# Expert-tile phase: every engine's static trip count replaced by a run-time tile count with guarded steps

A Trainium2 kernel in raw Bass, reviewed for correctness before it was run.

## The reference

~~~python
import numpy as np
import jax
import jax.numpy as jnp
def _softmax(x, axis=-1):
    return jax.nn.softmax(x, axis=axis)
def _gelu(x):
    return jax.nn.gelu(x, approximate=True)
def _silu(x):
    return jax.nn.silu(x)
def _sigmoid(x):
    return jax.nn.sigmoid(x)
def _layernorm(x, axis=-1, eps=1e-05):
    m = jnp.mean(x, axis=axis, keepdims=True)
    v = jnp.var(x, axis=axis, keepdims=True)
    return (x - m) / jnp.sqrt(v + eps)
def _scatter_add(tgt, idx, src, axis=0):
    return tgt.at[idx].add(src)
def _segment_sum(src, seg, n):
    return jax.ops.segment_sum(src, seg, n)
kernel_name = 'mk_lm_tower_d1_tok_ids1024_r4_7cb979'
def setup_inputs(seed: int=0):
    np.random.seed(seed)
    _w = jnp.asarray
    def _rec_inputs():
        import jax
        import jax.numpy as jnp
        _rk = jax.random.key(seed)
        x = jax.random.randint(jax.random.fold_in(_rk, 1), (32, 128), 0, 200, jnp.int32)
        return x
    x = _rec_inputs()
    def _L0_tok_setup():
        import jax, jax.numpy as jnp
        import numpy as np
        NUM_LEVELS = 32
        SCALE = 0.15
        OPEN_TOKENS = jnp.array([40, 91, 123], dtype=jnp.int32)
        CLOSE_TOKENS = jnp.array([41, 93, 125], dtype=jnp.int32)
        def _compute_levels(token_ids, num_levels):
            is_open = (token_ids[..., None] == OPEN_TOKENS).any(-1)
            is_close = (token_ids[..., None] == CLOSE_TOKENS).any(-1)
            delta = is_open.astype(jnp.int32) - is_close.astype(jnp.int32)
            def step(lvl, d):
                lvl = jnp.clip(lvl + d, 0, num_levels - 1)
                return (lvl, lvl)
            init = jnp.zeros(token_ids.shape[0], dtype=jnp.int32)
            _, levels = jax.lax.scan(step, init, delta.T)
            return levels.T
        key = jax.random.key(seed)
        k1, k2 = jax.random.split(key)
        token_ids = jax.random.randint(k1, (8, 2048), 0, 200, dtype=jnp.int32)
        level_emb = jax.random.normal(k2, (NUM_LEVELS, 256), dtype=jnp.float32)
        return {'token_ids': token_ids, 'level_emb': level_emb}
    _L0_tok_all = _L0_tok_setup()
    _L0_tok_in = {k: v for k, v in _L0_tok_all.items() if k in ('level_emb',)}
    del _L0_tok_all
    def _L0_attn_setup():
        import jax, jax.numpy as jnp
        import numpy as np
        HIDDEN = 256
        STATE = 16
        BATCH = 4
        SEQ = 512
        LN_EPS = 1e-05
        def _selective_scan(x_ssm, dt, A, Bm, Cm):
            Bsz, L, D = x_ssm.shape
            N = A.shape[1]
            def step(h, inp):
                xt, dtt, bt, ct = inp
                dA = jnp.exp(A[None] * dtt[..., None])
                dB = dtt[..., None] * bt[:, None, :]
                h = dA * h + dB * xt[..., None]
                y = jnp.sum(h * ct[:, None, :], axis=-1)
                return (h, y)
            h0 = jnp.zeros((Bsz, D, N), x_ssm.dtype)
            xs = (jnp.swapaxes(x_ssm, 0, 1), jnp.swapaxes(dt, 0, 1), jnp.swapaxes(Bm, 0, 1), jnp.swapaxes(Cm, 0, 1))
            _, ys = jax.lax.scan(step, h0, xs)
            return jnp.swapaxes(ys, 0, 1)
        key = jax.random.key(seed)
        ks = jax.random.split(key, 16)
        D, N = (HIDDEN, STATE)
        s = 0.02
        return {'x': jax.random.normal(ks[0], (BATCH, SEQ, D), dtype=jnp.float32), 'w_in': jax.random.normal(ks[1], (2 * D, D), dtype=jnp.float32) * s, 'b_in': jnp.zeros((2 * D,), jnp.float32), 'w_dt': jax.random.normal(ks[2], (D, D), dtype=jnp.float32) * s, 'b_dt': jnp.zeros((D,), jnp.float32), 'A_log': jax.random.normal(ks[3], (D, N), dtype=jnp.float32), 'w_B': jax.random.normal(ks[4], (N, D), dtype=jnp.float32) * s, 'b_B': jnp.zeros((N,), jnp.float32), 'w_C': jax.random.normal(ks[5], (N, D), dtype=jnp.float32) * s, 'b_C': jnp.zeros((N,), jnp.float32), 'D': jnp.ones((D,), jnp.float32), 'w_out': jax.random.normal(ks[6], (D, D), dtype=jnp.float32) * s, 'b_out': jnp.zeros((D,), jnp.float32), 'gamma': jnp.ones((D,), jnp.float32), 'beta': jnp.zeros((D,), jnp.float32)}
    _L0_attn_all = _L0_attn_setup()
    _L0_attn_in = {k: v for k, v in _L0_attn_all.items() if k in ('w_in', 'b_in', 'w_dt', 'b_dt', 'A_log', 'w_B', 'b_B', 'w_C', 'b_C', 'D', 'w_out', 'b_out', 'gamma', 'beta')}
    del _L0_attn_all
    def _L0_ffn_setup():
        import jax, jax.numpy as jnp
        import numpy as np
        HID, FFN, E, K = (256, 1024, 8, 2)
        CAP_FACTOR = 1.25
        key = jax.random.key(seed)
        k1, k2, k3, k4 = jax.random.split(key, 4)
        B, T = (4, 512)
        x = jax.random.normal(k1, (B, T, HID), dtype=jnp.float32)
        router_w = jax.random.normal(k2, (E, HID), dtype=jnp.float32) * 0.02
        w1 = jax.random.normal(k3, (E, HID, FFN), dtype=jnp.float32) * 0.02
        w2 = jax.random.normal(k4, (E, FFN, HID), dtype=jnp.float32) * 0.02
        return {'x': x, 'router_w': router_w, 'w1': w1, 'w2': w2}
    _L0_ffn_all = _L0_ffn_setup()
    _L0_ffn_in = {k: v for k, v in _L0_ffn_all.items() if k in ('router_w', 'w1', 'w2')}
    del _L0_ffn_all
    return {'x': x, 'L0_tok_level_emb': _L0_tok_in['level_emb'], 'L0_attn_w_in': _L0_attn_in['w_in'], 'L0_attn_b_in': _L0_attn_in['b_in'], 'L0_attn_w_dt': _L0_attn_in['w_dt'], 'L0_attn_b_dt': _L0_attn_in['b_dt'], 'L0_attn_A_log': _L0_attn_in['A_log'], 'L0_attn_w_B': _L0_attn_in['w_B'], 'L0_attn_b_B': _L0_attn_in['b_B'], 'L0_attn_w_C': _L0_attn_in['w_C'], 'L0_attn_b_C': _L0_attn_in['b_C'], 'L0_attn_D': _L0_attn_in['D'], 'L0_attn_w_out': _L0_attn_in['w_out'], 'L0_attn_b_out': _L0_attn_in['b_out'], 'L0_attn_gamma': _L0_attn_in['gamma'], 'L0_attn_beta': _L0_attn_in['beta'], 'L0_ffn_router_w': _L0_ffn_in['router_w'], 'L0_ffn_w1': _L0_ffn_in['w1'], 'L0_ffn_w2': _L0_ffn_in['w2']}
def reference(x, L0_tok_level_emb, L0_attn_w_in, L0_attn_b_in, L0_attn_w_dt, L0_attn_b_dt, L0_attn_A_log, L0_attn_w_B, L0_attn_b_B, L0_attn_w_C, L0_attn_b_C, L0_attn_D, L0_attn_w_out, L0_attn_b_out, L0_attn_gamma, L0_attn_beta, L0_ffn_router_w, L0_ffn_w1, L0_ffn_w2):
    import jax
    import jax.numpy as jnp
    def _L0_tok_ref(token_ids, level_emb):
        import jax, jax.numpy as jnp
        import numpy as np
        NUM_LEVELS = 32
        SCALE = 0.15
        OPEN_TOKENS = jnp.array([40, 91, 123], dtype=jnp.int32)
        CLOSE_TOKENS = jnp.array([41, 93, 125], dtype=jnp.int32)
        def _compute_levels(token_ids, num_levels):
            is_open = (token_ids[..., None] == OPEN_TOKENS).any(-1)
            is_close = (token_ids[..., None] == CLOSE_TOKENS).any(-1)
            delta = is_open.astype(jnp.int32) - is_close.astype(jnp.int32)
            def step(lvl, d):
                lvl = jnp.clip(lvl + d, 0, num_levels - 1)
                return (lvl, lvl)
            init = jnp.zeros(token_ids.shape[0], dtype=jnp.int32)
            _, levels = jax.lax.scan(step, init, delta.T)
            return levels.T
        levels = _compute_levels(token_ids, NUM_LEVELS)
        hierarchy_pos = level_emb[levels]
        return hierarchy_pos * SCALE
    def _L0_attn_ref(x, w_in, b_in, w_dt, b_dt, A_log, w_B, b_B, w_C, b_C, D, w_out, b_out, gamma, beta):
        import jax, jax.numpy as jnp
        import numpy as np
        HIDDEN = 256
        STATE = 16
        BATCH = 4
        SEQ = 512
        LN_EPS = 1e-05
        def _selective_scan(x_ssm, dt, A, Bm, Cm):
            Bsz, L, D = x_ssm.shape
            N = A.shape[1]
            def step(h, inp):
                xt, dtt, bt, ct = inp
                dA = jnp.exp(A[None] * dtt[..., None])
                dB = dtt[..., None] * bt[:, None, :]
                h = dA * h + dB * xt[..., None]
                y = jnp.sum(h * ct[:, None, :], axis=-1)
                return (h, y)
            h0 = jnp.zeros((Bsz, D, N), x_ssm.dtype)
            xs = (jnp.swapaxes(x_ssm, 0, 1), jnp.swapaxes(dt, 0, 1), jnp.swapaxes(Bm, 0, 1), jnp.swapaxes(Cm, 0, 1))
            _, ys = jax.lax.scan(step, h0, xs)
            return jnp.swapaxes(ys, 0, 1)
        residual = x
        xz = x @ w_in.T + b_in
        x_ssm, z = jnp.split(xz, 2, axis=-1)
        z = jax.nn.silu(z)
        dt = jax.nn.softplus(x_ssm @ w_dt.T + b_dt)
        Bm = x_ssm @ w_B.T + b_B
        Cm = x_ssm @ w_C.T + b_C
        A = -jnp.exp(A_log)
        y = _selective_scan(x_ssm, dt, A, Bm, Cm)
        y = y + D[None, None, :] * x_ssm
        y = y * z
        y = y @ w_out.T + b_out
        pre = y + residual
        mu = jnp.mean(pre, axis=-1, keepdims=True)
        var = jnp.mean(jnp.square(pre - mu), axis=-1, keepdims=True)
        return (pre - mu) * jax.lax.rsqrt(var + LN_EPS) * gamma + beta
    def _L0_ffn_ref(x, router_w, w1, w2):
        import jax, jax.numpy as jnp
        import numpy as np
        HID, FFN, E, K = (256, 1024, 8, 2)
        CAP_FACTOR = 1.25
        B, T, H = x.shape
        N = B * T
        x_flat = x.reshape(N, H)
        C = max(1, int(CAP_FACTOR * N / E * K))
        logits = x_flat @ router_w.T
        probs = jax.nn.softmax(logits, axis=-1)
        top_v, top_i = jax.lax.top_k(probs, K)
        top_v = top_v / jnp.sum(top_v, axis=-1, keepdims=True)
        out = jnp.zeros_like(x_flat)
        for k in range(K):
            eid = top_i[:, k]
            gate = top_v[:, k]
            onehot = jax.nn.one_hot(eid, E, dtype=jnp.int32)
            pos = jnp.take_along_axis(jnp.cumsum(onehot, axis=0), eid[:, None], axis=1)[:, 0] - 1
            keep = pos < C
            slot = jnp.where(keep, eid * C + pos, E * C)
            buf = jnp.zeros((E * C + 1, H), dtype=x.dtype).at[slot].add(x_flat * keep[:, None].astype(x.dtype))
            expert_in = buf[:E * C].reshape(E, C, H)
            h = jax.nn.gelu(jnp.einsum('ech,ehf->ecf', expert_in, w1), approximate=False)
            y = jnp.einsum('ecf,efh->ech', h, w2)
            tok = y.reshape(E * C, H)[jnp.minimum(slot, E * C - 1)]
            out = out + tok * (gate * keep.astype(x.dtype))[:, None]
        return out.reshape(B, T, H)
    h = _L0_tok_ref(x, L0_tok_level_emb)
    h = h + _L0_attn_ref(_layernorm(h, axis=-1), L0_attn_w_in, L0_attn_b_in, L0_attn_w_dt, L0_attn_b_dt, L0_attn_A_log, L0_attn_w_B, L0_attn_b_B, L0_attn_w_C, L0_attn_b_C, L0_attn_D, L0_attn_w_out, L0_attn_b_out, L0_attn_gamma, L0_attn_beta)
    h = h + _L0_ffn_ref(_layernorm(h, axis=-1), L0_ffn_router_w, L0_ffn_w1, L0_ffn_w2)
    return h
_drawn_inputs = setup_inputs
def setup_inputs(seed=0):
    import zlib
    import numpy as np
    out = dict(_drawn_inputs(seed))
    spreads = {'L0_attn_b_in': (0.0, 0.792),
     'L0_attn_b_dt': (0.0, 0.8),
     'L0_attn_b_B': (0.0, 0.8),
     'L0_attn_b_C': (0.0, 0.8),
     'L0_attn_D': (1.0, 0.6),
     'L0_attn_b_out': (0.0, 0.8),
     'L0_attn_gamma': (1.0, 0.2),
     'L0_attn_beta': (0.0, 0.1)}
    factors = {'L0_attn_w_dt': 8.0, 'L0_attn_A_log': 8.0, 'L0_attn_w_B': 5.002, 'L0_attn_w_C': 8.0}
    for name, (base, spread) in spreads.items():
        noise = np.random.default_rng([zlib.crc32(name.encode()), seed]).standard_normal(out[name].shape)
        drawn = base * np.exp(spread * noise) if base else spread * noise
        out[name] = jnp.asarray(drawn.astype(out[name].dtype))
    for name, factor in factors.items():
        out[name] = (out[name] * factor).astype(out[name].dtype)
    return out
~~~

## The kernel before

This version passed the check below.

Parts that the change does not touch are left out, as marked.

~~~python
import concourse.bass as bass
from concourse import mybir
from contextlib import ExitStack
BATCH, SEQ = 32, 128
NTOK = BATCH * SEQ
LEVELS = 32
HID = 256
STATE = 16
FFN = 1024
EXPERTS = 8
TOPK = 2
CAP = max(1, int(1.25 * NTOK / EXPERTS * TOPK))
TOK_SCALE = 0.15
EPS = 1e-5
P = 128
GCH = P // STATE
GROUPS = HID // GCH
CHUNK = 512
NCHUNK = NTOK // CHUNK
TILES = CHUNK // P
COPIES = 3 * LEVELS
TT = 256
REGION = TOPK * CAP
DUMMY_ROW = EXPERTS * REGION
FTILES = (TOPK * NTOK + EXPERTS * (TT - 1)) // TT
NROWS = DUMMY_ROW + TT
XW = HID + EXPERTS + 1
INIT_PARTS = 9
DROP = 1.0e6
X_UP = 16.0
W_UP = 64.0
H_UP = 16.0
# ... lines 33 to 39 left out
def program(nc, x_tok, level_emb, w_inT, b_in, w_dtT, b_dt, a_log, w_BT, b_B, w_CT, b_C, d_skip,
            w_outT, b_out, gamma, beta, router_wT, w1, w2, out):
    f32, bf16, f16, i32 = mybir.dt.float32, mybir.dt.bfloat16, mybir.dt.float16, mybir.dt.int32
    ALU, ACT, AX = mybir.AluOpType, mybir.ActivationFunctionType, mybir.AxisListType
    ctx = ExitStack()
    with ctx:
        def sb(name, shape, dt=f32):
            return ctx.enter_context(nc.sbuf_tensor(name, shape, dt))
        def ps(name, shape, dt=f32):
            return ctx.enter_context(nc.psum_tensor(name, shape, dt))
        def sem(name):
            return ctx.enter_context(nc.semaphore(name))
        level_dram = nc.dram_tensor("level_scratch", [BATCH, SEQ], f32, kind="Internal").ap()
        rows_dram = nc.dram_tensor("dispatch_rows", [NROWS, XW], f32, kind="Internal").ap()
        WSEC = 2 * FFN
# ... lines 55 to 59 left out
        T_N = HID * STATE
# ... lines 61 to 67 left out
        def part(phase, n, dt=f32):
            words = n if dt in (f32, i32) else n // 2
            at = used[phase]
            used[phase] += words
# ... lines 72 to 74 left out
        TA, TB, TC, TZ, TDX, TRB, THB = 0, T_N, 2 * T_N, 2 * T_N + P, 2 * T_N + P + HID, 2 * T_N + P + 2 * HID, 2 * T_N + P + 3 * HID
        NTAB = 2 * T_N + P + 4 * HID
        SMALL = NTAB - TC
        table = part(0, NTAB, bf16)[0:COPIES, :]
        onehot = part(0, NTOK, bf16)[0:COPIES, :]
        HRING, ARING = 16, 4
# ... lines 81 to 85 left out
        PIECE = FFN // 2
        PIECES = 8
        stage = part(0, 2 * PIECE)
        FR = 3
# ... lines 90 to 139 left out
        NP = HID + 2 * STATE
# ... lines 141 to 151 left out
        lev = weights[:, 1 * 4 * WSEC:2 * 4 * WSEC].bitcast(f32)[0:BATCH, 10 * HID:10 * HID + 12 * SEQ]
        x_int = lev[:, 0:SEQ].bitcast(i32)
        x_f = lev[:, SEQ:2 * SEQ]
        acc = [lev[:, 2 * SEQ:3 * SEQ], lev[:, 3 * SEQ:4 * SEQ]]
        sc0, sc1, sc_o = lev[:, 4 * SEQ:6 * SEQ], lev[:, 6 * SEQ:8 * SEQ], lev[:, 8 * SEQ:10 * SEQ]
        lev_c = lev[:, 10 * SEQ:11 * SEQ]
        NE = EXPERTS
        lg = sb("lg", [P, TILES, NE])
        lg2 = sb("lg2", [P, TILES, NE])
        eq = sb("eq", [P, TILES, NE])
        cs = sb("cs", [P, TILES * NE])
        top = sb("top", [P, 3, TILES])
        hot = sb("hot", [P, TILES, 2, NE], bf16)
        dif = sb("dif", [P, TILES, NE])
        seen = sb("seen", [P, TILES + 1, 2 * NE])
        counts = sb("counts", [P, 2, TILES * 2 * NE])
        pos = sb("pos", [P, TILES, 2, NE])
        kept = sb("kept", [P, TILES, 2, NE])
        slot = sb("slot", [P, TILES, NE])
        mul1 = sb("mul1", [P, TILES, 2, NE])
        mul2 = sb("mul2", [P, TILES, 2, NE])
        red1 = sb("red1", [P, TILES, 2])
        red2 = sb("red2", [P, TILES, 2])
        drop = sb("drop", [P, TILES, 2])
        slot_i = sb("slot_i", [P, TILES, 2], i32)
        NT10 = REGION // TT
        FT = FTILES + 1
        thr = sb("thr", [1, NT10])
        tile_no = sb("tile_no", [1, FT])
        one8 = sb("one8", [1, NE])
        stage_at = [0]
        def row(n):
            at = stage_at[0]
            stage_at[0] += n
            assert stage_at[0] <= 2 * PIECE
            return stage[0:1, at:at + n]
        le = row(FT * NE).rearrange("p (i e) -> p i e", e=NE)
        le2 = row(FT * NE).rearrange("p (i e) -> p i e", e=NE)
        gt = row(NE * NT10).rearrange("p (e k) -> p e k", e=NE)
        cnt, n8, nt, ntc = row(2 * NE), row(NE), row(NE), row(NE)
        ex, bel, rw1, rw2 = row(FT), row(FT), row(FT), row(FT)
        tile_expert = sb("tile_expert", [1, FT], i32)
        tile_row = sb("tile_row", [1, FT], i32)
        tgate = [part(1, 2) for k in range(FR)]
        gate = [part(1, 2) for k in range(FR)]
        tok_i = [part(1, 2, i32) for k in range(FR)]
        bank = [ps(f"bank{k}", [P, CHUNK]) for k in range(4)]
        misc = ps("misc", [P, CHUNK])
        xbank, bbank = bank[0:2], bank[2:4] + [misc]
        ybank = ps("ybank", [P, CHUNK])
        pre = ps("pre", [P, TILES * HID])
        logit_ps = pre[:, 0:TILES * NE].rearrange("p (j e) -> p j e", e=NE)
        cnt_ps = pre[:, 64:192].rearrange("p (k f) -> p k f", k=2)
        xTp16 = misc[:, :].bitcast(f16).rearrange("p (l c t) -> p l c t", l=2, c=2)
        yb = [ybank, pre[:, 0:CHUNK], pre[:, CHUNK:2 * CHUNK]]
        ld_tok, ld_emb, ld_w, ld_p, ld_a, ld_d, ld_g = [sem(f"ld_{k}") for k in ("tok", "emb", "w", "p", "a", "d", "g")]
        consts = sem("consts")
        consts2 = sem("consts2")
        rows_init = sem("rows_init")
        vstep = sem("vstep")
        lev_out, lev_back = sem("lev_out"), sem("lev_back")
        p_var, p_std, p_x0, p_x0T, p_x0Ts, p_xz, p_xzs, p_xsT, p_xsTs, p_dbc, p_abs, p_exp = [
            sem(f"p_{k}") for k in ("var", "std", "x0", "x0T", "x0Ts", "xz", "xzs", "xsT", "xsTs", "dbc", "abs", "exp")]
        p_zc, p_ez, p_eA, p_arg, p_v, p_hi, p_r, p_mid, p_tab, p_hot = [
            sem(f"p_{k}") for k in ("zc", "ez", "eA", "arg", "v", "hi", "r", "mid", "tab", "hot")]
        x_ready, x_copied, b_ready, scan_done = sem("x_ready"), sem("x_copied"), sem("b_ready"), sem("scan_done")
        mul_v, mul_p, sum_done, v_done = sem("mul_v"), sem("mul_p"), sem("sum_done"), sem("v_done")
        pre_ready, hb_ready, var1, std1, t1_ready, h_ready = [
            sem(k) for k in ("pre_ready", "hb_ready", "var1", "std1", "t1_ready", "h_ready")]
# ... lines 221 to 225 left out
        w_hi, w_lo = sem("w_hi"), sem("w_lo")
        tiles_ready, scan_phase_over = sem("tiles_ready"), sem("scan_phase_over")
        f_in = [sem(f"f_in{k}") for k in range(FR)]
        f_tp, f_xT, f_h, f_g, f_hi, f_lo, f_y, f_tg, f_gate, f_meta, f_ys, f_out = [
            sem(f"f_{k}") for k in ("tp", "xT", "h", "g", "hi", "lo", "y", "tg", "gate", "meta", "ys", "out")]
        XPER = GROUPS + 4
        def xpos(q):
            return q if q < 4 else (q + 2 if q < 18 else q + 3)
        C_POS, Z_POS = 4, (20, 35)
        VEC_MULS = [q for q in range(GROUPS) if q % 4 == 3]
        POOL_MULS = [q for q in range(GROUPS) if q not in VEC_MULS]
        def muls_before(group_list, q):
            return sum(1 for k in group_list if k < q)
        S_GATE, S_STATS1, S_GAMMA, S_H = (21, 5), (10, 11, 12, 12), 13, 17
        S_STATS2, S_NORM2, S_LOW, S_CHOOSE, S_PLACE = 19, 22, 27, 30, 36
        A_STD1, A_STD2, A_NORM2, A_HIGH, A_TURNED = 16, 23, 25, 27, (28, 30)
        T_PROJECT, T_BASE, T_TURN, T_LOGITS, T_COUNT = (7, 9, 10, 11), 17, (27, 29), (29, 31), 36
        P_SEND = 11
        T_SUM = 8
        def piece_slot(k):
            return 2 + 3 * k
        def wait(eng, s, n):
            if not isinstance(n, int) or n > 0:
                eng.wait_ge(s, n)
        def chunks(eng, body):
            body(0, True, False, False)
            body(1, True, True, False)
            with eng.Fori(2, NCHUNK) as c:
                body(c, True, True, True)
            body(NCHUNK, False, True, True)
            body(NCHUNK + 1, False, False, True)
        def ahead(m, u, k):
            return FR * (m + (u + k) // FR) + (u + k) % FR, (u + k) % FR, m + (u + k) // FR
        block = ctx.enter_context(nc.Block())
        @block.sync
        def _(sp_):
            dma = sp_.dma_start
            dma(x_int, x_tok).then_inc(ld_tok, 16)
            for k in range(3):
                dma(emb[k * LEVELS:(k + 1) * LEVELS, :], level_emb).then_inc(ld_emb, 16)
            dma(pro_w, w_inT.rearrange("(c p) n -> p c n", p=P)).then_inc(ld_w, 16)
            dma(bin_b, b_in.partition_broadcast(COPIES)).then_inc(ld_w, 16)
            dma(pro_p[:, :, 0:HID], w_dtT.rearrange("(c p) n -> p c n", p=P)).then_inc(ld_p, 16)
            dma(pro_p[:, :, HID:HID + STATE], w_BT.rearrange("(c p) n -> p c n", p=P)).then_inc(ld_p, 16)
            dma(pro_p[:, :, HID + STATE:NP], w_CT.rearrange("(c p) n -> p c n", p=P)).then_inc(ld_p, 16)
            dma(bp_b[:, 0:HID], b_dt.partition_broadcast(COPIES)).then_inc(ld_p, 16)
            dma(bp_b[:, HID:HID + STATE], b_B.partition_broadcast(COPIES)).then_inc(ld_p, 16)
            dma(bp_b[:, HID + STATE:NP], b_C.partition_broadcast(COPIES)).then_inc(ld_p, 16)
            dma(expA, a_log.rearrange("d n -> (d n)").partition_broadcast(COPIES)).then_inc(ld_a, 16)
            sp_.wait_ge(p_hot, 1)
            dma(level_dram, lev_c).then_inc(lev_out, 16)
            sp_.wait_ge(lev_out, 16)
            dma(lev_all, level_dram.rearrange("b t -> (b t)").partition_broadcast(COPIES)).then_inc(lev_back, 16)
            dma(d_b, d_skip.partition_broadcast(COPIES)).then_inc(ld_d, 16)
            dma(bo_b, b_out.partition_broadcast(COPIES)).then_inc(ld_d, 16)
            dma(be_b, beta.partition_broadcast(COPIES)).then_inc(ld_d, 16)
            dma(gamma_b[:, :], gamma.partition_broadcast(P)).then_inc(ld_g, 16)
            dma(wo[:, :, :], w_outT.rearrange("(c p) n -> p c n", p=P)).then_inc(ld_g, 16)
            dma(rw[:, :, :], router_wT.rearrange("(c p) n -> p c n", p=P)).then_inc(ld_g, 16)
            sp_.wait_ge(consts2, 1)
            blk = NROWS // TT // INIT_PARTS
            for k in range(INIT_PARTS):
# ... lines 288 to 291 left out
            def load_piece(c, k):
                wait(sp_, w_lo, PIECES * c + k - 1)
                dst = stage[:, (k % 2) * PIECE:(k % 2 + 1) * PIECE]
                if k < 4:
# ... lines 296 to 298 left out
                    src = w2[bass.ds(c, 1), (k - 4) * 2 * P:(k - 3) * 2 * P, :].rearrange("e (j p) n -> p (e j) n", p=P)
                    dma(dst.rearrange("p (j n) -> p j n", j=2), src).then_inc(w_loaded[k % 2], 16)
            def store_h(cp):
                sp_.wait_ge(h_ready, TILES * cp + TILES)
                dma(out[bass.ds(cp * CHUNK, CHUNK), :].rearrange("(j p) n -> p j n", p=P), rows4[:, :, :]).then_inc(h_stored, 16)
            def body(c, main, prev, prev2):
                for q in range(GROUPS):
                    if prev:
                        for k in range(PIECES):
                            if q == max(piece_slot(k - 2), 0):
                                load_piece(c - 1, k)
                        if q == S_H + 1:
                            store_h(c - 1)
            chunks(sp_, body)
            sp_.wait_ge(scattered, 16 * 2 * TILES * NCHUNK)
            sp_.wait_ge(tiles_ready, 1)
            sp_.wait_ge(scan_phase_over, 4)
            def load_x(i, s, first):
                if not first:
                    sp_.wait_ge(f_tp, i - FR + 1)
                    sp_.wait_ge(f_meta, i - FR + 1)
                row = sp_.value_load(tile_row[0:1, bass.ds(i, 1)], min_val=0, max_val=DUMMY_ROW)
                dma(x_in[s], rows_dram[bass.ds(row, TT), :].rearrange("(s p) w -> p s w", p=P)).then_inc(f_in[s], 16)
            for i in range(FR):
                load_x(i, i, True)
            with sp_.Fori(1, FTILES // FR) as m:
                for u in range(FR):
                    load_x(FR * m + u, u, False)
        @block.gpsimd
        def _(pool):
            g = nc.gpsimd
            n = [0]
            def link(ins):
                ins.then_inc(consts, 1)
                n[0] += 1
                pool.wait_ge(consts, n[0])
            def diag(t, last=False):
                link(g.memset(t[:, :], 0.0))
                link(g.affine_select(out=t[:, :], in_=t[:, :], compare_op=ALU.not_equal, fill=1.0, base=0,
                                     pattern=[[-1, P]], channel_multiplier=1))
            for k in range(3):
                link(g.iota(lvl_id[k * LEVELS:(k + 1) * LEVELS, :], pattern=[[0, 1]], base=0, channel_multiplier=1,
                            allow_small_or_imprecise_dtypes=True))
                link(g.memset(not_first[k * LEVELS:(k + 1) * LEVELS, :], 0.0 if k == 0 else -1.0))
                link(g.memset(last_copy[k * LEVELS:(k + 1) * LEVELS, :], -1.0 if k == 2 else 0.0))
            diag(ident)
            diag(ident16)
            link(g.memset(tri[:, :], 1.0))
            link(g.affine_select(out=tri[:, :], in_=tri[:, :], compare_op=ALU.is_ge, fill=0.0, base=0,
                                 pattern=[[1, P]], channel_multiplier=-1))
            link(g.memset(ones[:, :], 1.0))
            link(g.memset(sel[:, :, :], 1.0))
            link(g.affine_select(out=sel[:, :, :], in_=sel[:, :, :], compare_op=ALU.is_ge, fill=0.0, base=0,
# ... lines 352 to 362 left out
            link(g.iota(thr[:, :], pattern=[[TT, NT10]], base=0, channel_multiplier=0,
                        allow_small_or_imprecise_dtypes=True))
            link(g.iota(tile_no[:, :], pattern=[[1, FT]], base=0, channel_multiplier=0,
                        allow_small_or_imprecise_dtypes=True))
            link(g.memset(a_all.rearrange("p (s t) -> p s t", t=SEQ)[:, :, 0:1], 0.0))
            link(g.memset(init_row[:, :, :], 0.0))
            link(g.iota(init_row[:, :, XW - 1:XW].bitcast(i32), pattern=[[P, 2], [0, 1]], base=NTOK, channel_multiplier=1))
            pool.drain().then_inc(consts2, 1)
            last_row, last_sum = pool.to_reg(DUMMY_ROW - 1), pool.to_reg(NTOK + TT - 1)
            rows_sent, sums_sent = pool.alloc_register("rows_sent"), pool.alloc_register("sums_sent")
            pool.reg_mov(rows_sent, 0)
            pool.reg_mov(sums_sent, 0)
            def mul(c, q):
                pool.wait_ge(scan_done, GROUPS * c + q + 1)
                if q == POOL_MULS[0]:
                    pool.wait_ge(x_copied, XPER * c + C_POS + 2)
                g.tensor_tensor(hslot(q), hslot(q), c_sb, ALU.mult).then_inc(mul_p, 1)
            def send(cp, j, k):
                if j == 0 and k == 0:
                    pool.wait_ge(route_done, cp + 1)
                    pool.reg_add(rows_sent, rows_sent, 16 * TOPK * TILES)
                    pool.wait_ge(rows_init, 16 * (2 * INIT_PARTS + 1))
                g.indirect_dma_start(
                    out=rows_dram, out_offset=bass.IndirectOffsetOnAxis(slot_i[:, j, k:k + 1], 0),
                    in_=payload[:, j, :], in_offset=None, bounds_check=last_row,
                    oob_is_err=False).then_inc(scattered, 16)
            def body(c, main, prev, prev2):
                pairs = [(j, k) for j in range(TILES) for k in range(TOPK)]
                for q in POOL_MULS:
                    if main:
                        mul(c, q)
                    if prev2 and q >= P_SEND and pairs:
                        send(c - 2, *pairs.pop(0))
            chunks(pool, body)
            pool.drain().then_inc(scan_phase_over, 1)
            def step(m, u):
                i, s, _ = ahead(m, u, 0)
                pool.wait_ge(f_ys, i + 1)
                pool.wait_ge(f_meta, i + 1)
                if not isinstance(i, int) or i > 0:
                    pool.wait_ge(f_out, sums_sent)
                pool.reg_add(sums_sent, sums_sent, 32)
                pool.wait_ge(h_stored, 16 * NCHUNK)
                for k in range(2):
                    g.indirect_dma_start(
                        out=out, out_offset=bass.IndirectOffsetOnAxis(tok_i[s][:, k:k + 1], 0),
                        in_=y_sb[s][:, k, :], in_offset=None, compute_op=ALU.add,
                        bounds_check=last_sum, oob_is_err=True).then_inc(f_out, 16)
            for u in range(FR):
                step(0, u)
            with pool.Fori(1, FTILES // FR) as m:
                for u in range(FR):
                    step(m, u)
            pool.wait_ge(scattered, rows_sent)
            pool.wait_ge(f_out, sums_sent)
        @block.scalar
        def _(act):
            A = nc.scalar.activation
            act.wait_ge(p_var, 1)
            A(nrm[0:COPIES, 1, 0:1], nrm[0:COPIES, 0, 0:1], ACT.Sqrt).then_inc(p_std, 1)
            act.wait_ge(ld_a, 16)
            A(expA, expA, ACT.Exp).then_inc(p_eA, 1)
            act.wait_ge(p_zc, 1)
            A(sp[8], sp[8], ACT.Exp).then_inc(p_ez, 1)
            act.wait_ge(p_abs, 1)
            A(sp[1], sp[0], ACT.Exp, scale=-1.0).then_inc(p_exp, 1)
            def split(k, v, hi):
                act.wait_ge(p_v, k + 1)
                A(hi, v, ACT.Copy).then_inc(p_hi, 1)
                act.wait_ge(p_r, k + 1)
                A(hi, v, ACT.Copy).then_inc(p_mid, 1)
            split(0, small, small_h)
            act.wait_ge(p_arg, 1)
            A(tab_v, tab_v, ACT.Exp, scale=-1.0).then_inc(p_v, 1)
            split(1, tab_v, tab_h)
            split(2, tab_v, tab_h)
            def copy_decay(c, q):
                act.wait_ge(x_ready, XPER * c + xpos(q) + 1)
# ... lines 441 to 454 left out
            def weight_hi(c, k):
                if isinstance(c, int) and c == NCHUNK - 1 and k == 0:
                    act.wait_ge(sum_done, 8 * NCHUNK)
                act.wait_ge(w_loaded[k % 2], 16 * (PIECES // 2 * c + k // 2 + 1))
# ... lines 459 to 501 left out
            act.wait_ge(scan_phase_over, 4)
            def take_x(i, s, m):
                act.wait_ge(f_in[s], 16 * (m + 1))
                e = act.value_load(tile_expert[0:1, bass.ds(i, 1)], min_val=0, max_val=NE - 1)
                wait(act, f_gate, i - FR + 1)
                A(tgate[s][:, :].unsqueeze(2), x_in[s][:, :, bass.ds(HID + e, 1)], ACT.Tanh, scale=0.5).then_inc(f_tg, 1)
                act.wait_ge(f_tp, i + 1)
                wait(act, f_h, 4 * (i - FR + 1))
                A(x_T[s], xTp16, ACT.Copy).then_inc(f_xT, 1)
            def activate(i, s):
                for b in range(4):
                    act.wait_ge(f_h, 4 * i + b + 1)
                    wait(act, f_lo, 4 * (i - 1) + b + 1)
                    A(g_sb[b], bank[b][:, :], ACT.Gelu, scale=1.0 / (X_UP * W_UP)).then_inc(f_g, 1)
                    act.wait_ge(f_g, 4 * i + b + 1)
                    if b == 0:
                        wait(act, f_y, i - FR + 1)
                    A(h_hi[s][:, 2 * b:2 * b + 2, :], g_sb[b].rearrange("p (j t) -> p j t", j=2), ACT.Copy,
                      scale=H_UP).then_inc(f_hi, 1)
            act.wait_ge(tiles_ready, 1)
            take_x(0, 0, 0)
            activate(0, 0)
            take_x(1, 1, 0)
            def step(m, u):
                i1, s1, _ = ahead(m, u, 1)
                i2, s2, m2 = ahead(m, u, 2)
                if not isinstance(m, int) or i1 < FTILES:
                    activate(i1, s1)
                if not isinstance(m, int) or i2 < FTILES:
                    take_x(i2, s2, m2)
            for u in range(FR):
                step(0, u)
            with act.Fori(1, FTILES // FR - 1) as m:
                for u in range(FR):
                    step(m, u)
            for u in range(FR):
                step(FTILES // FR - 1, u)
        @block.vector
        def _(dve):
            v = nc.vector
            n = [0]
            base = [0]
            def done(ins):
                ins.then_inc(vstep, 1)
                n[0] += 1
            def after():
                dve.wait_ge(vstep, base[0] + n[0])
            def link(ins):
                done(ins)
                after()
            dve.wait_ge(ld_tok, 16)
            link(v.tensor_copy(x_f, x_int))
            link(v.tensor_scalar(acc[0], x_f, 40.0, None, ALU.is_equal))
            link(v.scalar_tensor_tensor(acc[1], x_f, 91.0, acc[0], ALU.is_equal, ALU.add))
            link(v.scalar_tensor_tensor(acc[0], x_f, 123.0, acc[1], ALU.is_equal, ALU.add))
            link(v.scalar_tensor_tensor(acc[1], x_f, 41.0, acc[0], ALU.is_equal, ALU.subtract))
            link(v.scalar_tensor_tensor(acc[0], x_f, 93.0, acc[1], ALU.is_equal, ALU.add))
            link(v.memset(sc0, 0.0))
            link(v.memset(sc1, 0.0))
            ev = "p (t k) -> p t k"
            link(v.scalar_tensor_tensor(sc0.rearrange(ev, k=2)[:, :, 0], x_f, 125.0, acc[0], ALU.is_equal, ALU.add))
            link(v.memset(sc1.rearrange(ev, k=2)[:, :, 0], -float(LEVELS - 1)))
# ... lines 564 to 725 left out
            def choose(cp, i):
# ... lines 727 to 749 left out
                else:
                    done(v.tensor_copy(payload[:, :, XW - 1:XW].bitcast(i32), tok_f[:, :].unsqueeze(2)))
            CHOOSE_STEPS, PLACE_STEPS = 13, 12
            def place(cp, i):
# ... lines 754 to 818 left out
            LN_STEPS, CHOOSE_COUNT, PLACE_COUNT = TILES + (1 + TILES) + 1, 14, 15
            PER_BODY = 2 * LN_STEPS + CHOOSE_COUNT + PLACE_COUNT
            body(0, True, False, False)
            body(1, True, True, False)
            before = n[0]
            with dve.Fori(2, NCHUNK) as c:
                base[0] = (c - 2) * PER_BODY + before
                n[0] = 0
                body(c, True, True, True)
                assert n[0] == PER_BODY, n[0]
            n[0] = before + PER_BODY * (NCHUNK - 2)
            base[0] = 0
            body(NCHUNK, False, True, True)
            body(NCHUNK + 1, False, False, True)
            link(v.tensor_scalar(cnt[:, :], seen[0:1, TILES, :], float(CAP), None, ALU.min))
            link(v.tensor_tensor(n8[:, :], cnt[:, 0:NE], cnt[:, NE:2 * NE], ALU.add))
            link(v.tensor_tensor(gt[:, :, :], n8[:, :].unsqueeze(2).to_broadcast([1, NE, NT10]),
                                 thr[:, :].unsqueeze(1).to_broadcast([1, NE, NT10]), ALU.is_gt))
            link(v.tensor_reduce(nt[:, :], gt[:, :, :], AX.X, ALU.add))
            link(v.tensor_tensor_scan(ntc[:, :], one8[:, :], nt[:, :], 0.0, ALU.mult, ALU.add))
            link(v.tensor_tensor(le[:, :, :], tile_no[:, :].unsqueeze(2).to_broadcast([1, FT, NE]), ntc[:, :].unsqueeze(1).to_broadcast([1, FT, NE]), ALU.is_ge))
            link(v.tensor_tensor(le2[:, :, :], le[:, :, :], nt[:, :].unsqueeze(1).to_broadcast([1, FT, NE]), ALU.mult))
            link(v.tensor_reduce(ex[:, :], le[:, :, :], AX.X, ALU.add))
            link(v.tensor_reduce(bel[:, :], le2[:, :, :], AX.X, ALU.add))
            link(v.tensor_tensor(rw1[:, :], tile_no[:, :], bel[:, :], ALU.subtract))
            link(v.tensor_scalar(rw2[:, :], ex[:, :], float(REGION), None, ALU.mult))
            link(v.scalar_tensor_tensor(bel[:, :], rw1[:, :], float(TT), rw2[:, :], ALU.mult, ALU.add))
            link(v.tensor_scalar(tile_row[:, :], bel[:, :], float(DUMMY_ROW), None, ALU.min))
            v.tensor_scalar(tile_expert[:, :], ex[:, :], float(NE - 1), None, ALU.min).then_inc(tiles_ready, 1)
            dve.drain().then_inc(scan_phase_over, 1)
            dve.wait_ge(scan_phase_over, 4)
            def low_half(i, s):
                for b in range(4):
                    dve.wait_ge(f_hi, 4 * i + b + 1)
                    if b == 0:
                        wait(dve, f_y, i - FR + 1)
                    pair = "p (j t) -> p j t"
                    v.scalar_tensor_tensor(h_lo[s][:, 2 * b:2 * b + 2, :], g_sb[b].rearrange(pair, j=2), H_UP,
                                           h_hi[s][:, 2 * b:2 * b + 2, :], ALU.mult, ALU.subtract).then_inc(f_lo, 1)
            def meta(i, s, m):
                back = 0.5 / (H_UP * W_UP)
                dve.wait_ge(f_tg, i + 1)
                wait(dve, f_ys, i - FR + 1)
                v.tensor_scalar(gate[s][:, :], tgate[s][:, :], back, back, ALU.mult, ALU.add).then_inc(f_gate, 1)
                dve.wait_ge(f_in[s], 16 * (m + 1))
                wait(dve, f_out, 32 * (i - FR + 1))
                v.tensor_copy(tok_i[s][:, :].unsqueeze(2), x_in[s][:, :, XW - 1:XW].bitcast(i32)).then_inc(f_meta, 1)
            def evacuate(i, s):
                dve.wait_ge(f_y, i + 1)
                dve.wait_ge(f_gate, i + 1)
                wait(dve, f_out, 32 * (i - FR + 1))
                last = None
                for k in range(2):
                    last = v.tensor_scalar(y_sb[s][:, k, :], yb[s][:, k * HID:(k + 1) * HID], gate[s][:, k:k + 1], None, ALU.mult)
                last.then_inc(f_ys, 1)
            meta(0, 0, 0)
            low_half(0, 0)
            meta(1, 1, 0)
            def step(m, u):
                i, s, _ = ahead(m, u, 0)
                i1, s1, _ = ahead(m, u, 1)
                i2, s2, m2 = ahead(m, u, 2)
                if not isinstance(m, int) or i1 < FTILES:
                    low_half(i1, s1)
                evacuate(i, s)
                if not isinstance(m, int) or i2 < FTILES:
                    meta(i2, s2, m2)
            for u in range(FR):
                step(0, u)
            with dve.Fori(1, FTILES // FR - 1) as m:
                for u in range(FR):
                    step(m, u)
            for u in range(FR):
                step(FTILES // FR - 1, u)
        @block.tensor
        def _(pe):
            mm = nc.tensor.matmul
            pe.wait_ge(consts2, 1)
            pe.wait_ge(p_x0, 1)
            for k in range(2):
                last = nc.tensor.transpose(misc[:, k * COPIES:(k + 1) * COPIES], x0[:, k * P:(k + 1) * P], ident[0:COPIES, 0:COPIES])
            last.then_inc(p_x0T, 1)
            pe.wait_ge(p_x0Ts, 1)
            pe.wait_ge(ld_w, 32)
            for k in range(2):
                last = mm(ybank[0:COPIES, :], rowsT[:, k, :], pro_w[:, k, :], start=(k == 0), stop=(k == 1))
            last.then_inc(p_xz, 1)
            pe.wait_ge(p_xzs, 1)
            for k in range(2):
                last = nc.tensor.transpose(misc[:, k * COPIES:(k + 1) * COPIES], xz[:, k * P:(k + 1) * P], ident[0:COPIES, 0:COPIES])
            last.then_inc(p_xsT, 1)
            pe.wait_ge(p_xsTs, 1)
            pe.wait_ge(ld_p, 96)
            for k in range(2):
                last = mm(ybank[0:COPIES, 0:NP], rowsT[:, k, :], pro_p[:, k, :], start=(k == 0), stop=(k == 1))
            last.then_inc(p_dbc, 1)
            pe.wait_ge(p_tab, 3)
            pe.wait_ge(ld_g, 48)
            def hot_cols(c, at, n):
# ... lines 918 to 934 left out
            def sum_states(c, b):
                half, blk = b // 4, b % 4
                if blk == 0:
                    wait(pe, v_done, 2 * c + half)
                    mm(ybank[:, :], table[:, TDX + half * P:TDX + (half + 1) * P], hot_cols(c, 0, CHUNK), start=True, stop=False)
                q1 = 4 * b + 4
                pe.wait_ge(mul_v, len(VEC_MULS) * c + muls_before(VEC_MULS, q1))
                pe.wait_ge(mul_p, len(POOL_MULS) * c + muls_before(POOL_MULS, q1))
                for m in range(4):
                    last = mm(ybank[32 * m:32 * m + 32, :], sel[:, blk, :], hslot(4 * b + m), start=False, stop=(blk == 3))
                last.then_inc(sum_done, 1)
            def project_out(cp, j):
# ... lines 947 to 950 left out
                for half in range(2):
                    at = half * CHUNK + j * P
                    mm(o, v_sb[:, at:at + P], wo[:, half, :], start=(half == 0), stop=False)
                mm(o, hot_cols(cp, j * P, P), table[:, TRB:TRB + HID], start=False, stop=True).then_inc(pre_ready, 1)
            def row_base_terms(cp):
                pe.wait_ge(t1_ready, TILES * cp + TILES)
# ... lines 957 to 1003 left out
            pe.wait_ge(scan_phase_over, 4)
            pe.wait_ge(tiles_ready, 1)
            pe.wait_ge(w_lo, PIECES * NCHUNK)
            def expert_of(i):
                return pe.value_load(tile_expert[0:1, bass.ds(i, 1)], min_val=0, max_val=NE - 1)
            def turn_rows(i, s, m):
                pe.wait_ge(f_in[s], 16 * (m + 1))
                wait(pe, f_xT, i)
# ... lines 1012 to 1017 left out
                last.then_inc(f_tp, 1)
            def first_product(i, s):
                e = expert_of(i)
                pe.wait_ge(f_xT, i + 1)
                for j in range(8):
# ... lines 1023 to 1026 left out
                    for c in range(2):
                        at = c * FFN + j * P
                        wh, wl = wsec(e, W1H, at, P), wsec(e, W1L, at, P)
                        mm(o, wh, x_T[s][:, 0, c, :], start=(c == 0), stop=False)
                        mm(o, wh, x_T[s][:, 1, c, :], start=False, stop=False)
                        last = mm(o, wl, x_T[s][:, 0, c, :], start=False, stop=(c == 1))
                    if j % 2 == 1:
                        last.then_inc(f_h, 1)
            def second_product(i, s):
                e = expert_of(i)
                pe.wait_ge(f_lo, 4 * i + 4)
                wait(pe, f_ys, i - FR + 1)
                for k in range(2):
                    o = yb[s][:, k * HID:(k + 1) * HID]
                    for j in range(8):
                        hh, hl = h_hi[s][:, j, k * P:(k + 1) * P], h_lo[s][:, j, k * P:(k + 1) * P]
                        wh, wl = wsec(e, W2H, j * HID, HID), wsec(e, W2L, j * HID, HID)
                        mm(o, hh, wh, start=(j == 0), stop=False)
                        mm(o, hh, wl, start=False, stop=False)
                        last = mm(o, hl, wh, start=False, stop=(j == 7))
                last.then_inc(f_y, 1)
            turn_rows(0, 0, 0)
            first_product(0, 0)
            turn_rows(1, 1, 0)
            def step(m, u):
                i, s, _ = ahead(m, u, 0)
                i1, s1, _ = ahead(m, u, 1)
                i2, s2, m2 = ahead(m, u, 2)
                if not isinstance(m, int) or i1 < FTILES:
                    first_product(i1, s1)
                if not isinstance(m, int) or i2 < FTILES:
                    turn_rows(i2, s2, m2)
                second_product(i, s)
            for u in range(FR):
                step(0, u)
            with pe.Fori(1, FTILES // FR - 1) as m:
                for u in range(FR):
                    step(m, u)
            for u in range(FR):
                step(FTILES // FR - 1, u)
def kernel(**inputs):
    import numpy as np
    import concourse.bacc as bacc
    from concourse.bass_utils import run_bass_kernel_spmd
    order = np.array(channel_order())
    a = {k: np.asarray(v) for k, v in inputs.items()}
    z_rows = HID + order
    w_in = np.concatenate([a["L0_attn_w_in"][:HID], a["L0_attn_w_in"][z_rows]], axis=0)
    b_in = np.concatenate([a["L0_attn_b_in"][:HID], a["L0_attn_b_in"][z_rows]], axis=0)
    laid = {
        "x_tok": a["x"], "level_emb": a["L0_tok_level_emb"], "w_inT": w_in.T, "b_in": b_in,
        "w_dtT": a["L0_attn_w_dt"].T, "b_dt": a["L0_attn_b_dt"], "a_log": a["L0_attn_A_log"],
        "w_BT": a["L0_attn_w_B"].T, "b_B": a["L0_attn_b_B"], "w_CT": a["L0_attn_w_C"].T, "b_C": a["L0_attn_b_C"],
        "d_skip": a["L0_attn_D"], "w_outT": a["L0_attn_w_out"].T[order], "b_out": a["L0_attn_b_out"],
        "gamma": a["L0_attn_gamma"], "beta": a["L0_attn_beta"], "router_wT": a["L0_ffn_router_w"].T,
        "w1": a["L0_ffn_w1"], "w2": a["L0_ffn_w2"],
    }
    nc = bacc.Bacc("TRN2", target_bir_lowering=False, num_devices=1)
    arrays, args = {}, []
    for name, value in laid.items():
        value = np.ascontiguousarray(value)
        arrays[f"in_{name}"] = value
        args.append(nc.dram_tensor(f"in_{name}", value.shape, mybir.dt.from_np(value.dtype), kind="ExternalInput").ap())
    out = nc.dram_tensor("out_0", (NTOK + TT, HID), mybir.dt.float32, kind="ExternalOutput").ap()
    program(nc, *args, out)
# ... lines 1092 to 1094 left out
~~~

## The change

The mixture-of-experts phase used to run all 39 possible 256-row tiles, although routing usually fills fewer. The vector engine now writes the real number of tiles into `tile_count`. Every engine loads that number and runs step `i` only while `count > i`, through one shared helper, `tile_steps`. The separate epilogue goes away: the software pipeline runs ahead past the last real tile into dummy rows, and the per-tile tables grow by a few entries to cover it.

~~~diff
--- before.py
+++ after.py
@@ -174,9 +174,9 @@
         red2 = sb("red2", [P, TILES, 2])
         drop = sb("drop", [P, TILES, 2])
         slot_i = sb("slot_i", [P, TILES, 2], i32)
         NT10 = REGION // TT
-        FT = FTILES + 1
+        FT = FTILES + FR
         thr = sb("thr", [1, NT10])
         tile_no = sb("tile_no", [1, FT])
         one8 = sb("one8", [1, NE])
         stage_at = [0]
@@ -191,8 +191,9 @@
         cnt, n8, nt, ntc = row(2 * NE), row(NE), row(NE), row(NE)
         ex, bel, rw1, rw2 = row(FT), row(FT), row(FT), row(FT)
         tile_expert = sb("tile_expert", [1, FT], i32)
         tile_row = sb("tile_row", [1, FT], i32)
+        tile_count = sb("tile_count", [1, 1], i32)
         tgate = [part(1, 2) for k in range(FR)]
         gate = [part(1, 2) for k in range(FR)]
         tok_i = [part(1, 2, i32) for k in range(FR)]
         bank = [ps(f"bank{k}", [P, CHUNK]) for k in range(4)]
@@ -253,8 +254,20 @@
             with eng.Fori(2, NCHUNK) as c:
                 body(c, True, True, True)
             body(NCHUNK, False, True, True)
             body(NCHUNK + 1, False, False, True)
+        def tile_steps(eng, step):
+            count = eng.value_load(tile_count[0:1, 0:1], min_val=1, max_val=FTILES)
+            def guarded(m, u):
+                with eng.If(count > FR * m + u):
+                    step(m, u)
+                eng.end_ifs()
+            step(0, 0)
+            for u in range(1, FR):
+                guarded(0, u)
+            with eng.Fori(1, FTILES // FR) as m:
+                for u in range(FR):
+                    guarded(m, u)
         def ahead(m, u, k):
             return FR * (m + (u + k) // FR) + (u + k) % FR, (u + k) % FR, m + (u + k) // FR
         block = ctx.enter_context(nc.Block())
         @block.sync
@@ -320,11 +333,9 @@
                 row = sp_.value_load(tile_row[0:1, bass.ds(i, 1)], min_val=0, max_val=DUMMY_ROW)
                 dma(x_in[s], rows_dram[bass.ds(row, TT), :].rearrange("(s p) w -> p s w", p=P)).then_inc(f_in[s], 16)
             for i in range(FR):
                 load_x(i, i, True)
-            with sp_.Fori(1, FTILES // FR) as m:
-                for u in range(FR):
-                    load_x(FR * m + u, u, False)
+            tile_steps(sp_, lambda m, u: load_x(FR * (m + 1) + u, u, False))
         @block.gpsimd
         def _(pool):
             g = nc.gpsimd
             n = [0]
@@ -407,13 +418,10 @@
                     g.indirect_dma_start(
                         out=out, out_offset=bass.IndirectOffsetOnAxis(tok_i[s][:, k:k + 1], 0),
                         in_=y_sb[s][:, k, :], in_offset=None, compute_op=ALU.add,
                         bounds_check=last_sum, oob_is_err=True).then_inc(f_out, 16)
-            for u in range(FR):
-                step(0, u)
-            with pool.Fori(1, FTILES // FR) as m:
-                for u in range(FR):
-                    step(m, u)
+            pool.wait_ge(tiles_ready, 1)
+            tile_steps(pool, step)
             pool.wait_ge(scattered, rows_sent)
             pool.wait_ge(f_out, sums_sent)
         @block.scalar
         def _(act):
@@ -524,19 +532,11 @@
             take_x(1, 1, 0)
             def step(m, u):
                 i1, s1, _ = ahead(m, u, 1)
                 i2, s2, m2 = ahead(m, u, 2)
-                if not isinstance(m, int) or i1 < FTILES:
-                    activate(i1, s1)
-                if not isinstance(m, int) or i2 < FTILES:
-                    take_x(i2, s2, m2)
-            for u in range(FR):
-                step(0, u)
-            with act.Fori(1, FTILES // FR - 1) as m:
-                for u in range(FR):
-                    step(m, u)
-            for u in range(FR):
-                step(FTILES // FR - 1, u)
+                activate(i1, s1)
+                take_x(i2, s2, m2)
+            tile_steps(act, step)
         @block.vector
         def _(dve):
             v = nc.vector
             n = [0]
@@ -843,8 +843,9 @@
             link(v.tensor_tensor(rw1[:, :], tile_no[:, :], bel[:, :], ALU.subtract))
             link(v.tensor_scalar(rw2[:, :], ex[:, :], float(REGION), None, ALU.mult))
             link(v.scalar_tensor_tensor(bel[:, :], rw1[:, :], float(TT), rw2[:, :], ALU.mult, ALU.add))
             link(v.tensor_scalar(tile_row[:, :], bel[:, :], float(DUMMY_ROW), None, ALU.min))
+            link(v.tensor_copy(tile_count[:, :], ntc[:, NE - 1:NE]))
             v.tensor_scalar(tile_expert[:, :], ex[:, :], float(NE - 1), None, ALU.min).then_inc(tiles_ready, 1)
             dve.drain().then_inc(scan_phase_over, 1)
             dve.wait_ge(scan_phase_over, 4)
             def low_half(i, s):
@@ -877,20 +878,12 @@
             def step(m, u):
                 i, s, _ = ahead(m, u, 0)
                 i1, s1, _ = ahead(m, u, 1)
                 i2, s2, m2 = ahead(m, u, 2)
-                if not isinstance(m, int) or i1 < FTILES:
-                    low_half(i1, s1)
+                low_half(i1, s1)
                 evacuate(i, s)
-                if not isinstance(m, int) or i2 < FTILES:
-                    meta(i2, s2, m2)
-            for u in range(FR):
-                step(0, u)
-            with dve.Fori(1, FTILES // FR - 1) as m:
-                for u in range(FR):
-                    step(m, u)
-            for u in range(FR):
-                step(FTILES // FR - 1, u)
+                meta(i2, s2, m2)
+            tile_steps(dve, step)
         @block.tensor
         def _(pe):
             mm = nc.tensor.matmul
             pe.wait_ge(consts2, 1)
@@ -1051,20 +1044,12 @@
             def step(m, u):
                 i, s, _ = ahead(m, u, 0)
                 i1, s1, _ = ahead(m, u, 1)
                 i2, s2, m2 = ahead(m, u, 2)
-                if not isinstance(m, int) or i1 < FTILES:
-                    first_product(i1, s1)
-                if not isinstance(m, int) or i2 < FTILES:
-                    turn_rows(i2, s2, m2)
+                first_product(i1, s1)
+                turn_rows(i2, s2, m2)
                 second_product(i, s)
-            for u in range(FR):
-                step(0, u)
-            with pe.Fori(1, FTILES // FR - 1) as m:
-                for u in range(FR):
-                    step(m, u)
-            for u in range(FR):
-                step(FTILES // FR - 1, u)
+            tile_steps(pe, step)
 def kernel(**inputs):
     import numpy as np
     import concourse.bacc as bacc
     from concourse.bass_utils import run_bass_kernel_spmd
~~~

## The check

The check is the build for the chip, then a run in the instruction-level simulator with its race detector on. The run must end, and the outputs must be finite and agree with the reference within bounds. The ways it can end:

A. it passes
B. a data race: two accesses to the same memory (SBUF, PSUM or DRAM) that nothing orders, a PSUM bank conflict among them
C. a semaphore race: a wait that different increments can meet, or an increment or clear that is not ordered with a wait and can change what the wait sees
D. deadlock or hang: instructions wait on each other for ever, whether the build finds the cycle, the simulator stops, or the run times out
E. NaN or inf turns up in an output or on the way
F. wrong values: finite, but they differ from the reference by more than the check allows
G. a read of memory that was never written or still holds another tile's data, or an access out of bounds
H. the build refuses the kernel: no space, an operand or instruction that the hardware rules do not allow, or a check of the builder such as low-precision accumulation
I. the chip stops the program with an error

## The review, before the run

**Sizes.** `FTILES` is (8192 + 8·255)//256 = 39 and `FR` is 3, so `Fori(1, FTILES // FR)` covers m = 1..12. With m = 0 unrolled, that is steps 0..38. The true count is the sum of ceil(n8/256), which is at most 39, so `max_val=FTILES` holds.

**Publication of `tile_count`.** `ntc` is an inclusive scan, so `ntc[:, NE - 1:NE]` is the total. The copy sits inside `link`, so the vector engine waits on `vstep` before the instruction that raises `tiles_ready`.
- Sync, scalar and tensor already wait for `tiles_ready`.
- Pool gains `pool.wait_ge(tiles_ready, 1)`.
- The vector engine has waited on its own `vstep`, and again on `scan_phase_over`.
- Nothing rewrites the word, so all five reads are ordered.

**Table bounds.** The furthest load is `load_x(FR * (m + 1) + u, ...)` at m = 12, u = 2, index 41. `FT = FTILES + FR` is 42. Scalar and vector reach tile 40, and the tensor engine's expert lookup reaches 39 in `first_product`. Entries past the count get `ex` = 8, and the minimum clamps the row to `DUMMY_ROW` = 20480 and the expert to 7. The load then ends at 20736 = `NROWS`. The init blocks, 81 = 9·9, appear to cover that range, so it should be neither out of bounds nor unwritten.

**Scratch rows.** 2·336 + 80 + 16 + 24 + 4·42 = 792 + 168 = 960 words, against `2 * PIECE` = 1024. The same two stage halves were in use before, so the ordering with the weight pieces is unchanged.

**Counts at the tail, N = count.** All engines run steps 0..N-1.
- Loads cover 0..N+2. `turn_rows`, `take_x` and `meta` cover 0..N+1. `first_product`, `activate` and `low_half` cover 0..N. `second_product`, `evacuate` and the sums cover 0..N-1.
- `load_x(N+2)` needs `f_tp` and `f_meta` at N; both reach N+2.
- `take_x(N+1)` needs `f_gate` at N-1, `f_tp` at N+2 and `f_h` at 4(N-1). All are reached.
- `activate(N)` needs `f_h` up to 4N+4, `f_lo` up to 4N and `f_y` at N-2. All are reached.
- `meta(N+1)` needs `f_tg` at N+2, `f_ys` at N-1 and `f_out` at 32(N-1). Pool supplies 32N.
- `turn_rows(N+1)` needs `f_xT` at N+1, which `take_x(N)` supplies one step earlier.

No wait asks for a tile that a guard skipped. N = 1 also closes, since the prologue covers tile 0 and part of tile 1.

**Slot reuse.** The last load overwrites the `x_in` slot of tile N-1. `f_tp` covers the tensor reads. `f_meta` covers the vector read and, through `f_tg`, the scalar Tanh. The extra work on tile N touches banks 0..3, `g_sb` and `h_hi`/`h_lo` under the same waits as any other tile.

**Pool's running total.** `reg_add(sums_sent, sums_sent, 32)` is inside the guard, so the closing wait asks for exactly 32N.

**Numerics.** Skipped tiles held only padding. The run-ahead tiles are never evacuated into `out`.

**Least trusted.** The control flow deserves the least trust. The condition `count > FR * m + u` is formed outside the guard, while bodies form the same expressions inside, such as `i + 1` = 3m+1. If a register computed in a skipped body were reused for the next condition, a late step could run and hang. `end_ifs()` presumably closes that scope, but its source is not shown.

Two smaller doubts remain. SBUF grows by about 28 bytes before padding, beside 128 KiB of weights and large phase areas, and the slack is not visible. The last load or two are never consumed, so at least one input DMA has no waiter when the program ends. That DMA races with nothing.

Chances: A 78%, B 3%, C 3%, D 5%, E 1%, F 1%, G 2%, H 6%, I 1%.

Forecast: A

## The result

The version failed with a semaphore race.

~~~text
SemaphoreRace: The program ends on core 0 but no engine of the core is ordered after these semaphore increments. Wait for each on core 0 before the program ends (a plain Pool drain also waits for Pool's own DMAs):
  semaphore $170 f_in1: SP (I-384) (incremented it to 192)
~~~

## The repair

A later version passed the same check. Against the failing version:

~~~diff
--- before.py
+++ after.py
@@ -320,27 +320,33 @@
                         for k in range(PIECES):
                             if q == max(piece_slot(k - 2), 0):
                                 load_piece(c - 1, k)
                         if q == S_H + 1:
                             store_h(c - 1)
             chunks(sp_, body)
             sp_.wait_ge(scattered, 16 * 2 * TILES * NCHUNK)
             sp_.wait_ge(tiles_ready, 1)
             sp_.wait_ge(scan_phase_over, 4)
+            rows_read = [sp_.alloc_register(f"rows_read{s}") for s in range(FR)]
+            for s in range(FR):
+                sp_.reg_mov(rows_read[s], 0)
             def load_x(i, s, first):
                 if not first:
                     sp_.wait_ge(f_tp, i - FR + 1)
                     sp_.wait_ge(f_meta, i - FR + 1)
                 row = sp_.value_load(tile_row[0:1, bass.ds(i, 1)], min_val=0, max_val=DUMMY_ROW)
                 dma(x_in[s], rows_dram[bass.ds(row, TT), :].rearrange("(s p) w -> p s w", p=P)).then_inc(f_in[s], 16)
+                sp_.reg_add(rows_read[s], rows_read[s], 16)
             for i in range(FR):
                 load_x(i, i, True)
             tile_steps(sp_, lambda m, u: load_x(FR * (m + 1) + u, u, False))
+            for s in range(FR):
+                sp_.wait_ge(f_in[s], rows_read[s])
         @block.gpsimd
         def _(pool):
             g = nc.gpsimd
             n = [0]
             def link(ins):
                 ins.then_inc(consts, 1)
                 n[0] += 1
                 pool.wait_ge(consts, n[0])
             def diag(t, last=False):
~~~

## Which parts matter

Each of these was run through the same check:

- only the part of the repair at lines 329 to 329 (from `def load_x(i, s, first):`) of the failing version: failed with a semaphore race, as before
- the repair without its part at lines 335 to 335 (from `for i in range(FR):`) of the failing version: failed with a semaphore race, as before
- the repair without its part at lines 338 to 338 (from `@block.gpsimd`) of the failing version: failed with a semaphore race, as before

## Why

The fault is that the sync engine now issues one more input load than any other engine waits for, and the program ends with that load's completion unobserved.

Sync runs `tile_steps(sp_, lambda m, u: load_x(FR * (m + 1) + u, u, False))`. Step i therefore loads tile i + 3. The prologue has already loaded tiles 0 to 2, so a run of N steps loads tiles 0 to N + 2.

The waits on `f_in[s]` stand in `turn_rows`, `take_x` and `meta`. In step i the tensor, scalar and vector engines call these for `i2`, which is i + 2. Their last tile is N + 1, and tile N + 2 has no reader and no wait.

The tool's number fixes N. `f_in1` stood at 192, which is 12 loads of 16. Slot 1 holds tiles 1, 4, 7 and so on, so its twelfth load is tile 34.

With N + 2 = 34, N is 32. The load comes from step 31, where m = 10 and u = 1, the last step the guard admits. The last loads of the other slots are tile 33 on slot 0 and tile 32 on slot 2. Both are consumed, which is why only `f_in1` is listed.

The version before had no such surplus. Its static loops loaded tiles 0 to 38, and tile 38 was turned, activated and evacuated. The change drops the `i2 < FTILES` limits and lets the scalar, vector and tensor engines run ahead past the last real tile, and sync runs ahead one tile further than they do.

Sync's stream ends right after its loop. Pool closes with `pool.wait_ge(scattered, rows_sent)` and `pool.wait_ge(f_out, sums_sent)`, but nothing there or elsewhere covers the last increment of `f_in`.

The repair keeps one register per slot in `rows_read`. It adds 16 after each load with `sp_.reg_add(rows_read[s], rows_read[s], 16)` and ends with `sp_.wait_ge(f_in[s], rows_read[s])` for every slot. The number of loads is known only at run time, so the target cannot be a constant; the repair counts it in a register, as pool already does with `sums_sent`.

This is a cure. Sync cannot finish until every load it issued has landed. The surplus load itself stays.

The runs of parts agree. The register set-up alone fails as before. Without the additions the targets stay 0, so the waits demand nothing, and the run fails. Without the closing waits the additions have no use, and it fails. The set-up is needed because the other two parts name the registers; a run without it is not shown.

By the counts, only the wait for the slot of tile N + 2 adds an ordering. The waits for the other two slots repeat what the consumers have already observed, but which slot is last depends on N. Not issuing the surplus load might be another repair; it was not run.

Some compute increments of the run-ahead also have no waiter. One is the `f_xT` increment of `take_x(N + 1)`. The tool does not list it and the passing version leaves it, so the check evidently does not object; why is not shown. Whether the failing version's outputs were right is not shown either.

## On a chip

Probably no harm to this program's outputs: the surplus rows are never read, and the load is issued once tile N - 1 has been turned and copied, about two steps before the end, though nothing enforces that it lands in time. A load that did outlive the program could still write `x_in` or raise `f_in` afterwards, and the Trainium skill's page "DMA: Bandwidth & Descriptors" asks that a DMA semaphore be 0 at its first use. That later harm is an inference from the page and the code, shown by no run on a chip.

## The review in hindsight

The review found the cause and waved it away: "so at least one input DMA has no waiter when the program ends. That DMA races with nothing." It tested the load only as a memory access. It assumed without checking that a DMA completion nobody observes is acceptable at the end of a program, then gave C 3% and forecast A.

Its own tail count held the answer. It wrote loads "0..N+2" against `turn_rows`, `take_x` and `meta` "0..N+1", so exactly one load is left over, where the review left it at "The last load or two".

Two lines in the code showed the rule the kernel follows. Pool ends with `pool.wait_ge(scattered, rows_sent)` and `pool.wait_ge(f_out, sums_sent)`, which serve no later instruction and exist only to close its DMAs. Sync's stream has no such line, and the old version needed none because its last load was consumed. A DMA's increment that no engine is ordered after at the program's end is reported here as a semaphore race, which is letter C.

The rest of the tail count agrees with the result: the run reached the end of the program, so no guarded step waited for a skipped tile. The review placed its least trust in the scope of the guard's registers, which the message does not concern.

## What to carry to other kernels

When a fixed trip count becomes a run-time one and the drain steps are dropped, list the last tile each engine produces and the last one each consumer waits for. Any DMA beyond the last wait needs a closing wait before the program ends, even if no one reads its data; for Pool's own DMAs the tool message also names a plain Pool drain. If the number of DMAs depends on run-time data, count them in a register next to the issue and wait for that register; the runs above show that in this repair the addition and the final wait are both needed.
